# A change to a kernel

A Trainium2 kernel in Tile. Each change is traced through the code before it is run; then its result is given, and at the end why.

## The inputs

The reference program's inputs, by name, type and shape:

~~~text
L0_attn_x: float32 [2, 4096, 256]
L0_attn_time_mix_k: float32 [256]
L0_attn_time_mix_v: float32 [256]
L0_attn_time_mix_r: float32 [256]
L0_attn_W_k: float32 [256, 256]
L0_attn_W_v: float32 [256, 256]
L0_attn_W_r: float32 [256, 256]
L0_attn_W_o: float32 [256, 256]
L0_attn_time_decay: float32 [256]
L0_attn_time_first: float32 [256]
L0_ffn_w1_w: float32 [1024, 256]
L0_ffn_w1_s: float32 [1024]
L0_ffn_w2_w: float32 [1024, 256]
L0_ffn_w2_s: float32 [1024]
L0_ffn_h1_w: float32 [1024, 1024]
L0_ffn_h1_s: float32 [1024]
L0_ffn_h2_w: float32 [1024, 1024]
L0_ffn_h2_s: float32 [1024]
L0_ffn_w3_w: float32 [256, 1024]
L0_ffn_w3_s: float32 [256]
~~~

## The kernel

This version passes the check below.

~~~python
from contextlib import ExitStack
import concourse.bass as bass
import concourse.tile as tile
from concourse import mybir
from concourse._compat import with_exitstack
F32 = mybir.dt.float32
F32R = mybir.dt.float32r
AF = mybir.ActivationFunctionType
ALU = mybir.AluOpType
P = 128
B, T, D, HID = 2, 4096, 256, 1024
TS = 512
ND = D // P
NH = HID // P
NT = T // TS
PIECE = 512
LN_EPS = 1e-5
NEG_CLAMP = -30.0
WKV_EPS = 1e-9
LOG_ZERO = -3.0e38
MK, MV, MR, DECAY, FIRST, S3 = (ND * n for n in range(6))
S1, S2, SH1, SH2 = (6 * ND + NH * n for n in range(4))
NVEC = 6 * ND + 4 * NH
@with_exitstack
def tile_rwkv_block(
    ctx: ExitStack,
    tc: tile.TileContext,
    x: bass.AP,
    vecs: bass.AP,
    w_attn: bass.AP,
    w1: bass.AP,
    w2: bass.AP,
    h1: bass.AP,
    h2: bass.AP,
    w3: bass.AP,
    out: bass.AP,
):
    nc = tc.nc
    flags = ctx.enter_context(tc.tile_pool(name="flags", bufs=1))
    with ExitStack() as inner:
        inexact = split_block(inner, tc, flags, x, vecs, w_attn, w1, w2, h1, h2, w3, out)
    count = nc.values_load(inexact, min_val=0, max_val=1)
    with tc.If(count > 0):
        with ExitStack() as inner:
            general_block(inner, tc, x, vecs, w_attn, w1, w2, h1, h2, w3, out)
def split_block(ctx, tc, flags, x, vecs, w_attn, w1, w2, h1, h2, w3, out):
    nc = tc.nc
    tensor, vector, scalar = nc.tensor, nc.vector, nc.scalar
    const = ctx.enter_context(tc.tile_pool(name="const", bufs=1))
    xpool = ctx.enter_context(tc.tile_pool(name="x", bufs=3))
    wide = ctx.enter_context(tc.tile_pool(name="wide", bufs=4))
    one = ctx.enter_context(tc.tile_pool(name="one", bufs=1))
    tmp = ctx.enter_context(tc.tile_pool(name="tmp", bufs=3))
    hid = ctx.enter_context(tc.tile_pool(name="hid", bufs=16))
    stream = ctx.enter_context(tc.tile_pool(name="stream", bufs=3))
    dram = ctx.enter_context(tc.tile_pool(name="dram", bufs=1, space=bass.MemoryType.DRAM))
    ps_attn = ctx.enter_context(tc.tile_pool(name="ps_attn", bufs=3, space=bass.MemoryType.PSUM))
    ps_sum = ctx.enter_context(tc.tile_pool(name="ps_sum", bufs=1, space=bass.MemoryType.PSUM))
    ps_ffn = ctx.enter_context(tc.tile_pool(name="ps_ffn", bufs=4, space=bass.MemoryType.PSUM))
    tiles = [(b, n) for b in range(B) for n in range(NT)]
    def hbm(t, b, n):
        return t[b, :, n * TS : (n + 1) * TS].rearrange("(h p) t -> p h t", p=P)
    def parts(i):
        n = 2 if i == 0 else 1
        return [slice(k * TS // n, (k + 1) * TS // n) for k in range(n)]
    def load_x(i):
        x_sb = xpool.tile([P, ND, TS], F32, tag="x", name="x_sb")
        queues = {0: (nc.sync, nc.scalar), 1: (nc.scalar,)}.get(i, (nc.gpsimd,))
        for p, queue in zip(parts(i), queues):
            queue.dma_start(out=x_sb[:, :, p], in_=hbm(x, *tiles[i])[:, :, p])
        return x_sb
    loaded = {i: load_x(i) for i in range(2)}
    vec = const.tile([P, NVEC], F32, name="vec")
    nc.sync.dma_start(out=vec, in_=vecs)
    wa_sb = const.tile([P, 4, ND, D], F32, name="wa_sb")
    nc.sync.dma_start(out=wa_sb, in_=w_attn)
    w1_sb = const.tile([P, ND, HID], F32R, name="w1_sb")
    w2_sb = const.tile([P, ND, HID], F32R, name="w2_sb")
    h1_sb = const.tile([P, NH, HID], F32R, name="h1_sb")
    w3_sb = const.tile([P, NH, D], F32R, name="w3_sb")
    h2_hbm = dram.tile([NH, P, NH, P], F32R, name="h2_hbm")
    for sb, src in ((w1_sb, w1), (w2_sb, w2), (h1_sb, h1)):
        nc.gpsimd.dma_start(out=sb, in_=src)
    for f in range(NH):
        nc.gpsimd.dma_start(out=h2_hbm[f], in_=h2[:, :, f * P : (f + 1) * P])
    nc.gpsimd.dma_start(out=w3_sb, in_=w3)
    eps = const.tile([P, 1], F32, name="eps")
    vector.memset(eps, LN_EPS)
    root = const.tile([P, 1], F32, name="root")
    def load_sqrt_table():
        return scalar.activation(root, eps, AF.Sqrt)
    load_sqrt_table()
    mean_w = const.tile([P, P], F32, name="mean_w")
    vector.memset(mean_w, 1.0 / D)
    mean_wr = const.tile([P, P], F32R, name="mean_wr")
    scalar.activation(mean_wr, mean_w, AF.Copy)
    unmix = const.tile([P, 3 * ND], F32, name="unmix")
    vector.tensor_scalar(unmix, vec[:, 0 : 3 * ND], -1.0, 1.0, ALU.mult, ALU.add)
    prev = const.tile([P, ND, 1], F32, name="prev")
    log_max = const.tile([P, ND], F32, name="log_max")
    numer = const.tile([P, ND], F32, name="numer")
    pieces = []
    for sb, src in ((w1_sb, w1), (w2_sb, w2), (h1_sb, h1), (w3_sb, w3)):
        n = src.shape[1] * src.shape[2] // PIECE
        sb, src = (t.rearrange("p a b -> p (a b)") for t in (sb, src))
        pieces += [(sb[:, k * PIECE : (k + 1) * PIECE], src[:, k * PIECE : (k + 1) * PIECE]) for k in range(n)]
    rounded = const.tile([P, len(pieces) + NH * (NH * P // PIECE)], F32, name="rounded")
    found = iter(range(rounded.shape[1]))
    def compare(kept, given, shape):
        raw = tmp.tile(shape, F32, tag="full", name="raw")
        nc.gpsimd.dma_start(out=raw, in_=given)
        j = next(found)
        vector.scalar_tensor_tensor(
            raw, raw, 1.0, kept.bitcast(F32), ALU.mult, ALU.not_equal, accum_out=rounded[:, j : j + 1]
        )
    def col(base, j):
        return vec[:, base + j : base + j + 1]
    def product(psum, weights, src):
        n = len(src)
        for c in range(n):
            tensor.matmul(psum, weights(c), src[c], start=c == 0, stop=c == n - 1)
    def split_product(psum, weights, src):
        n = len(src)
        for c in range(n):
            hi, lo = src[c]
            tensor.matmul(psum, weights(c), hi, start=c == 0, stop=False)
            tensor.matmul(psum, weights(c), lo, start=False, stop=c == n - 1)
    def split(hi, lo, full):
        scalar.activation(hi, full, AF.Copy)
        marks["split"] = vector.tensor_tensor(lo, full, hi.bitcast(F32), ALU.subtract)
    def average(psum, both, busy):
        if busy:
            pieces = one.tile([P, 2, TS], F32R, tag="sums", name="sums")
            split(pieces[:, 0, :], pieces[:, 1, :], both)
            split_product(psum, lambda c: mean_wr, [(pieces[:, 0, :], pieces[:, 1, :])])
        else:
            tensor.matmul(psum, mean_w, both, start=True, stop=True)
    def column_mean(src, mean, tag, parts, busy):
        both = one.tile([P, TS], F32, tag=tag, name="both")
        for p in parts:
            vector.tensor_tensor(both[:, p], src[:, 0, p], src[:, 1, p], ALU.add)
            average(mean[:, p], both[:, p], busy)
    def layernorm(src, mean, xc, tag, parts, busy):
        for p in parts:
            for h in range(ND):
                vector.tensor_tensor(xc[:, h, p], src[:, h, p], mean[:, p], ALU.subtract)
        yield
        sq = wide.tile([P, ND, TS], F32, tag="wide", name="sq")
        var = ps_sum.tile([P, TS], F32, tag="ps", name="var")
        rstd = one.tile([P, TS], F32, tag=tag, name="rstd")
        for p in parts:
            scalar.activation(sq[:, :, p], xc[:, :, p], AF.Square)
            marks["sq"] = vector.tensor_tensor(sq[:, 0, p], sq[:, 0, p], sq[:, 1, p], ALU.add)
            average(var[:, p], sq[:, 0, p], busy)
        for p in parts:
            scalar.activation(rstd[:, p], var[:, p], AF.Sqrt, bias=eps)
        yield
        for p in parts:
            vector.reciprocal(rstd[:, p], rstd[:, p])
            for h in range(ND):
                vector.tensor_tensor(xc[:, h, p], xc[:, h, p], rstd[:, p], ALU.mult)
        yield
    def wkv(h, k, v, r, y, parts, first):
        w, u = col(DECAY, h), col(FIRST, h)
        lm = one.tile([P, TS + 1], F32, tag="lm", name="lm")
        num = one.tile([P, TS + 1], F32, tag="num", name="num")
        if first:
            vector.memset(lm[:, 0:1], LOG_ZERO)
            vector.memset(num[:, 0:1], 0.0)
        else:
            vector.tensor_copy(lm[:, 0:1], log_max[:, h : h + 1])
            vector.tensor_copy(num[:, 0:1], numer[:, h : h + 1])
        def after(p):
            return slice(p.start + 1, p.stop + 1)
        sc = one.tile([P, 2, TS], F32, tag="sc", name="sc")
        so = one.tile([P, 2, TS], F32, tag="so", name="so")
        for p in parts:
            vector.tensor_tensor_scan(
                lm[:, after(p)], w.to_broadcast([P, p.stop - p.start]), k[:, p], lm[:, p.start : p.start + 1],
                ALU.add, ALU.max,
            )
            vector.scalar_tensor_tensor(sc[:, 1, p], lm[:, p], w, k[:, p], ALU.add, ALU.subtract)
            vector.tensor_scalar(sc[:, 0, p], sc[:, 1, p], NEG_CLAMP, 0.0, ALU.max, ALU.min)
            vector.tensor_scalar(sc[:, 1, p], sc[:, 1, p], 0.0, -NEG_CLAMP, ALU.max, ALU.min)
            scalar.activation(sc[:, 0, p], sc[:, 0, p], AF.Exp)
            scalar.activation(sc[:, 1, p], sc[:, 1, p], AF.Exp, scale=-1.0)
            vector.scalar_tensor_tensor(so[:, 1, p], k[:, p], u, lm[:, p], ALU.add, ALU.subtract)
            vector.tensor_scalar(so[:, 1, p], so[:, 1, p], NEG_CLAMP, -NEG_CLAMP, ALU.max, ALU.min)
        vector.tensor_copy(log_max[:, h : h + 1], lm[:, TS:])
        for p in parts:
            scalar.activation(so[:, 0, p], so[:, 1, p], AF.Sigmoid, scale=-1.0)
            marks["sigmoid"] = scalar.activation(so[:, 1, p], so[:, 1, p], AF.Sigmoid)
            scalar.activation(r[:, p], r[:, p], AF.Sigmoid)
        yield
        for p in parts:
            vector.tensor_tensor(sc[:, 1, p], sc[:, 1, p], v[:, p], ALU.mult)
            vector.tensor_tensor_scan(
                num[:, after(p)], sc[:, 0, p], sc[:, 1, p], num[:, p.start : p.start + 1], ALU.mult, ALU.add
            )
        vector.tensor_copy(numer[:, h : h + 1], num[:, TS:])
        yield
        for p in parts:
            vector.tensor_tensor(so[:, 0, p], so[:, 0, p], num[:, p], ALU.mult)
            vector.tensor_tensor(so[:, 1, p], so[:, 1, p], v[:, p], ALU.mult)
            vector.tensor_tensor(so[:, 0, p], so[:, 0, p], so[:, 1, p], ALU.add)
            vector.tensor_tensor(y[:, h, p], so[:, 0, p], r[:, p], ALU.mult)
        yield
    def normalise(i):
        x_sb = loaded.pop(i)
        if i + 1 < len(tiles) and i > 0:
            loaded[i + 1] = load_x(i + 1)
        pool, tag = (ps_ffn, "pf") if i == 1 else (ps_sum, "ps")
        mean = pool.tile([P, TS], F32, tag=tag, name="mean")
        column_mean(x_sb, mean, "rstd2" if i == 1 else "rstd1", parts(i), i > 0)
        if i == 1:
            yield
        xn = one.tile([P, ND, TS + 1], F32, tag="xn", name="xn")
        if tiles[i][1] == 0:
            vector.memset(xn[:, :, 0:1], 0.0)
        else:
            vector.tensor_copy(xn[:, :, 0:1], prev)
        yield from layernorm(x_sb, mean, xn[:, :, 1:], "rstd1", parts(i), i > 0)
        vector.tensor_copy(prev, xn[:, :, TS:])
        normal[i] = (x_sb, xn)
    def attention(i):
        first, ps_of = tiles[i][1] == 0, parts(i)
        x_sb, xn = normal.pop(i)
        mixed = []
        for m in range(3):
            mx = wide.tile([P, ND, TS], F32, tag="wide", name="mx")
            for p in ps_of:
                for h in range(ND):
                    j = m * ND + h
                    if i == 0:
                        scalar.activation(mx[:, h, p], xn[:, h, p], AF.Copy, scale=unmix[:, j : j + 1])
                    else:
                        vector.tensor_scalar(mx[:, h, p], xn[:, h, p], unmix[:, j : j + 1], None, ALU.mult)
                    vector.scalar_tensor_tensor(
                        mx[:, h, p], xn[:, h, p.start + 1 : p.stop + 1], vec[:, j : j + 1], mx[:, h, p],
                        ALU.mult, ALU.add,
                    )
            mixed.append(mx)
            yield
        y = wide.tile([P, ND, TS], F32, tag="wide", name="y")
        for h in range(ND):
            kvr = []
            for m, name in enumerate("kvr"):
                pool, tag = (ps_ffn, "pf") if i == 0 and h and name != "r" else (ps_attn, "pa")
                ps = pool.tile([P, TS], F32, tag=tag, name="ps_" + name)
                for p in ps_of:
                    product(
                        ps[:, p],
                        lambda c, m=m: wa_sb[:, m, c, h * P : (h + 1) * P],
                        [mixed[m][:, c, p] for c in range(ND)],
                    )
                kvr.append(ps)
            yield
            yield from wkv(h, *kvr, y, ps_of, first)
        for h in range(ND):
            ps = ps_attn.tile([P, TS], F32, tag="pa", name="ps_o")
            for p in ps_of:
                product(
                    ps[:, p],
                    lambda c: wa_sb[:, 3, c, h * P : (h + 1) * P],
                    [y[:, c, p] for c in range(ND)],
                )
                vector.tensor_tensor(x_sb[:, h, p], x_sb[:, h, p], ps[:, p], ALU.add)
        yield
        if i == 0:
            with tc.issue_after(marks["sigmoid"].ins):
                load_sqrt_table()
        mean = ps_sum.tile([P, TS], F32, tag="ps", name="mean")
        column_mean(x_sb, mean, "rstd2", ps_of, i > 0)
        x2 = wide.tile([P, ND, TS], F32, tag="wide", name="x2")
        yield from layernorm(x_sb, mean, x2, "rstd2", ps_of, i > 0)
        x2_hi = one.tile([P, ND, TS], F32R, tag="x2_hi", name="x2_hi")
        x2_lo = one.tile([P, ND, TS], F32R, tag="x2_lo", name="x2_lo")
        for p in ps_of:
            split(x2_hi[:, :, p], x2_lo[:, :, p], x2[:, :, p])
        got[i] = (x_sb, [(x2_hi[:, c, :], x2_lo[:, c, :]) for c in range(ND)])
    def hidden():
        return (
            hid.tile([P, TS], F32R, tag="hi", name="hi"),
            hid.tile([P, TS], F32R, tag="lo", name="lo"),
        )
    def ffn(i, x1, x2):
        checks = pieces[2 * (i - 1) : 2 * i] if i > 0 else []
        ha = []
        for f in range(NH):
            fs = slice(f * P, (f + 1) * P)
            pa = ps_ffn.tile([P, TS], F32, tag="pf", name="pa")
            split_product(pa, lambda c: w1_sb[:, c, fs], x2)
            pb = ps_ffn.tile([P, TS], F32, tag="pf", name="pb")
            split_product(pb, lambda c: w2_sb[:, c, fs], x2)
            full = tmp.tile([P, TS], F32, tag="full", name="gated")
            scalar.activation(full, pa, AF.Silu, scale=col(S1, f))
            vector.scalar_tensor_tensor(full, pb, col(S2, f), full, ALU.mult, ALU.mult)
            hi, lo = hidden()
            split(hi, lo, full)
            ha.append((hi, lo))
            yield
        for layer, scales in enumerate((SH1, SH2)):
            src, ha = ha, []
            for f in range(NH):
                fs = slice(f * P, (f + 1) * P)
                if layer == 1:
                    block = stream.tile([P, NH, P], F32R, tag="h2", name="h2_sb")
                    nc.sync.dma_start(out=block.bitcast(F32), in_=h2_hbm[f].bitcast(F32))
                ps = ps_ffn.tile([P, TS], F32, tag="pf", name="ph")
                split_product(ps, lambda c: block[:, c, :] if layer else h1_sb[:, c, fs], src)
                hi, lo = hidden()
                scalar.activation(hi, ps, AF.Gelu, scale=col(scales, f))
                full = tmp.tile([P, TS], F32, tag="full", name="full")
                scalar.activation(full, ps, AF.Gelu, scale=col(scales, f))
                vector.tensor_tensor(lo, full, hi.bitcast(F32), ALU.subtract)
                ha.append((hi, lo))
                if layer == 0 and f % 4 == 0 and checks:
                    compare(*checks.pop(), [P, PIECE])
                if layer == 1 and i == f + 1:
                    n = PIECE // P
                    for c in range(0, NH, n):
                        compare(block[:, c : c + n, :], h2[:, c : c + n, fs], [P, n, P])
                yield
        for h in range(ND):
            ps = ps_ffn.tile([P, TS], F32, tag="pf", name="po")
            split_product(ps, lambda c: w3_sb[:, c, h * P : (h + 1) * P], ha)
            vector.scalar_tensor_tensor(
                x1[:, h, :], ps, col(S3, h), x1[:, h, :], ALU.mult, ALU.add
            )
            yield
        nc.gpsimd.dma_start(out=hbm(out, *tiles[i]), in_=x1)
    def run(steps):
        for _ in steps:
            pass
    normal, got, marks = {}, {}, {}
    here, second = normalise(0), normalise(1)
    for _ in range(2):
        next(here)
    with tc.issue_after(marks["sq"].ins):
        next(second)
    with tc.issue_after(marks["split"].ins):
        run(here)
    here = attention(0)
    for _ in range(3 + 4 * ND + 3):
        next(here)
    with tc.issue_after(marks["sq"].ins):
        next(second)
    run(here)
    with tc.issue_after(marks["split"].ins):
        next(second)
    for i in range(len(tiles)):
        ahead = attention(i + 1) if i + 1 < len(tiles) else iter(())
        further = normalise(i + 2) if i + 2 < len(tiles) else iter(())
        for step, _ in enumerate(ffn(i, *got.pop(i))):
            if step >= NH:
                next(ahead, None)
            if i == 0 and step % 2:
                next(second, None)
            if step > 2 * NH - 2 and step % 2:
                next(further, None)
        run(ahead)
        run(further)
    assert len(pieces) <= 2 * (len(tiles) - 1)
    total = flags.tile([P, 1], F32, name="total")
    vector.tensor_reduce(total, rounded, mybir.AxisListType.X, ALU.add)
    everywhere = ps_attn.tile([P, 1], F32, tag="pa", name="everywhere")
    tensor.matmul(everywhere, mean_w, total, start=True, stop=True)
    inexact = flags.tile([P, 1], mybir.dt.int32, name="inexact")
    vector.tensor_scalar(inexact, everywhere, 0.0, None, ALU.is_gt)
    return inexact[0:1, 0:1]
def general_block(
    ctx: ExitStack,
    tc: tile.TileContext,
    x: bass.AP,
    vecs: bass.AP,
    w_attn: bass.AP,
    w1: bass.AP,
    w2: bass.AP,
    h1: bass.AP,
    h2: bass.AP,
    w3: bass.AP,
    out: bass.AP,
):
    nc = tc.nc
    tensor, vector, scalar = nc.tensor, nc.vector, nc.scalar
    const = ctx.enter_context(tc.tile_pool(name="const", bufs=1))
    xpool = ctx.enter_context(tc.tile_pool(name="x", bufs=2))
    wide = ctx.enter_context(tc.tile_pool(name="wide", bufs=4))
    one = ctx.enter_context(tc.tile_pool(name="one", bufs=1))
    two = ctx.enter_context(tc.tile_pool(name="two", bufs=2))
    hid = ctx.enter_context(tc.tile_pool(name="hid", bufs=2))
    ps_attn = ctx.enter_context(tc.tile_pool(name="ps_attn", bufs=3, space=bass.MemoryType.PSUM))
    ps_ffn = ctx.enter_context(tc.tile_pool(name="ps_ffn", bufs=5, space=bass.MemoryType.PSUM))
    tiles = [(b, n) for b in range(B) for n in range(NT)]
    def hbm(t, b, n):
        return t[b, :, n * TS : (n + 1) * TS].rearrange("(h p) t -> p h t", p=P)
    def load_x(i):
        x_sb = xpool.tile([P, ND, TS], F32, tag="x", name="x_sb")
        nc.sync.dma_start(out=x_sb, in_=hbm(x, *tiles[i]))
        return x_sb
    loaded = {0: load_x(0)}
    vec = const.tile([P, NVEC], F32, name="vec")
    nc.sync.dma_start(out=vec, in_=vecs)
    wa_sb = const.tile([P, 4, ND, D], F32, name="wa_sb")
    nc.sync.dma_start(out=wa_sb, in_=w_attn)
    w1_sb = const.tile([P, ND, HID], F32, name="w1_sb")
    w2_sb = const.tile([P, ND, HID], F32, name="w2_sb")
    h1_sb = const.tile([P, NH, HID], F32, name="h1_sb")
    h2_sb = const.tile([P, NH, HID], F32, name="h2_sb")
    w3_sb = const.tile([P, NH, D], F32, name="w3_sb")
    for sb, src in ((w1_sb, w1), (w2_sb, w2), (h1_sb, h1), (h2_sb, h2), (w3_sb, w3)):
        nc.sync.dma_start(out=sb, in_=src)
    mean_w = const.tile([P, P], F32, name="mean_w")
    vector.memset(mean_w, 1.0 / D)
    eps = const.tile([P, 1], F32, name="eps")
    vector.memset(eps, LN_EPS)
    unmix = const.tile([P, 3 * ND], F32, name="unmix")
    vector.tensor_scalar(unmix, vec[:, 0 : 3 * ND], -1.0, 1.0, ALU.mult, ALU.add)
    prev = const.tile([P, ND, 1], F32, name="prev")
    log_max = const.tile([P, ND], F32, name="log_max")
    numer = const.tile([P, ND], F32, name="numer")
    def col(base, j):
        return vec[:, base + j : base + j + 1]
    def product(psum, weights, src):
        n = len(src)
        for c in range(n):
            tensor.matmul(psum, weights(c), src[c], start=c == 0, stop=c == n - 1)
    def layernorm(src, dst, xc):
        mean = ps_attn.tile([P, TS], F32, tag="pa", name="mean")
        product(mean, lambda c: mean_w, [src[:, h, :] for h in range(ND)])
        for h in range(ND):
            vector.tensor_tensor(xc[:, h, :], src[:, h, :], mean, ALU.subtract)
        yield
        sq = wide.tile([P, ND, TS], F32, tag="wide", name="sq")
        scalar.activation(sq, xc, AF.Square)
        var = ps_attn.tile([P, TS], F32, tag="pa", name="var")
        product(var, lambda c: mean_w, [sq[:, h, :] for h in range(ND)])
        rstd = one.tile([P, TS], F32, tag="rstd", name="rstd")
        scalar.activation(rstd, var, AF.Sqrt, bias=eps)
        yield
        vector.reciprocal(rstd, rstd)
        for h in range(ND):
            vector.tensor_tensor(dst[:, h, :], xc[:, h, :], rstd, ALU.mult)
        yield
    def wkv(h, k, v, r, y, first):
        w, u = col(DECAY, h), col(FIRST, h)
        lm = one.tile([P, TS + 1], F32, tag="lm", name="lm")
        num = one.tile([P, TS + 1], F32, tag="num", name="num")
        if first:
            vector.memset(lm[:, 0:1], LOG_ZERO)
            vector.memset(num[:, 0:1], 0.0)
        else:
            vector.tensor_copy(lm[:, 0:1], log_max[:, h : h + 1])
            vector.tensor_copy(num[:, 0:1], numer[:, h : h + 1])
        vector.tensor_tensor_scan(
            lm[:, 1:], w.to_broadcast([P, TS]), k, lm[:, 0:1], ALU.add, ALU.max
        )
        vector.tensor_copy(log_max[:, h : h + 1], lm[:, TS:])
        old, new = lm[:, :TS], lm[:, 1:]
        sc = two.tile([P, 2, TS], F32, tag="sc", name="sc")
        vector.scalar_tensor_tensor(sc[:, 0, :], old, w, new, ALU.add, ALU.subtract)
        vector.tensor_tensor(sc[:, 1, :], k, new, ALU.subtract)
        vector.tensor_scalar(sc, sc, NEG_CLAMP, None, ALU.max)
        scalar.activation(sc, sc, AF.Exp)
        peak = one.tile([P, TS], F32, tag="peak", name="peak")
        vector.scalar_tensor_tensor(peak, k, u, old, ALU.add, ALU.max)
        so = two.tile([P, 2, TS], F32, tag="sc", name="so")
        vector.tensor_tensor(so[:, 0, :], old, peak, ALU.subtract)
        vector.scalar_tensor_tensor(so[:, 1, :], k, u, peak, ALU.add, ALU.subtract)
        vector.tensor_scalar(so, so, NEG_CLAMP, None, ALU.max)
        scalar.activation(so, so, AF.Exp)
        yield
        vector.tensor_tensor(sc[:, 1, :], sc[:, 1, :], v, ALU.mult)
        vector.tensor_tensor_scan(
            num[:, 1:], sc[:, 0, :], sc[:, 1, :], num[:, 0:1], ALU.mult, ALU.add
        )
        vector.tensor_copy(numer[:, h : h + 1], num[:, TS:])
        den = one.tile([P, TS], F32, tag="den", name="den")
        vector.tensor_tensor(den, so[:, 0, :], so[:, 1, :], ALU.add)
        vector.tensor_scalar(den, den, WKV_EPS, None, ALU.add)
        yield
        vector.reciprocal(den, den)
        vector.tensor_tensor(so[:, 0, :], so[:, 0, :], num[:, :TS], ALU.mult)
        vector.tensor_tensor(so[:, 1, :], so[:, 1, :], v, ALU.mult)
        yield
        vector.tensor_tensor(so[:, 0, :], so[:, 0, :], so[:, 1, :], ALU.add)
        vector.tensor_tensor(so[:, 0, :], so[:, 0, :], den, ALU.mult)
        vector.tensor_tensor(y[:, h, :], so[:, 0, :], r, ALU.mult)
        yield
    def attention(i, got):
        first = tiles[i][1] == 0
        x_sb = loaded.pop(i)
        if i + 1 < len(tiles):
            loaded[i + 1] = load_x(i + 1)
        xn = one.tile([P, ND, TS + 1], F32, tag="xn", name="xn")
        if first:
            vector.memset(xn[:, :, 0:1], 0.0)
        else:
            vector.tensor_copy(xn[:, :, 0:1], prev)
        xc = wide.tile([P, ND, TS], F32, tag="wide", name="xc")
        yield from layernorm(x_sb, xn[:, :, 1:], xc)
        vector.tensor_copy(prev, xn[:, :, TS:])
        mixed = []
        for m in range(3):
            mx = wide.tile([P, ND, TS], F32, tag="wide", name="mx")
            for h in range(ND):
                j = m * ND + h
                part = one.tile([P, TS], F32, tag="part", name="part")
                vector.tensor_scalar(part, xn[:, h, :TS], unmix[:, j : j + 1], None, ALU.mult)
                vector.scalar_tensor_tensor(
                    mx[:, h, :], xn[:, h, 1:], vec[:, j : j + 1], part, ALU.mult, ALU.add
                )
            mixed.append([mx[:, h, :] for h in range(ND)])
            yield
        y = wide.tile([P, ND, TS], F32, tag="wide", name="y")
        for h in range(ND):
            kvr = []
            for m, name in enumerate("kvr"):
                ps = ps_attn.tile([P, TS], F32, tag="pa", name="ps_" + name)
                product(ps, lambda c, m=m: wa_sb[:, m, c, h * P : (h + 1) * P], mixed[m])
                sb = one.tile([P, TS], F32, tag=name, name=name)
                scalar.activation(sb, ps, AF.Sigmoid if name == "r" else AF.Copy)
                kvr.append(sb)
            yield
            yield from wkv(h, *kvr, y, first)
        x1 = two.tile([P, ND, TS], F32, tag="x1", name="x1")
        for h in range(ND):
            ps = ps_attn.tile([P, TS], F32, tag="pa", name="ps_o")
            product(
                ps,
                lambda c: wa_sb[:, 3, c, h * P : (h + 1) * P],
                [y[:, c, :] for c in range(ND)],
            )
            vector.tensor_tensor(x1[:, h, :], x_sb[:, h, :], ps, ALU.add)
        yield
        x2 = one.tile([P, ND, TS], F32, tag="x2", name="x2")
        yield from layernorm(x1, x2, x2)
        got[i] = (x1, x2)
    def ffn(i, x1, x2):
        src = [x2[:, c, :] for c in range(ND)]
        ha = hid.tile([P, NH, TS], F32, tag="hid", name="ha")
        for f in range(NH):
            fs = slice(f * P, (f + 1) * P)
            pa = ps_ffn.tile([P, TS], F32, tag="pf", name="pa")
            product(pa, lambda c: w1_sb[:, c, fs], src)
            pb = ps_ffn.tile([P, TS], F32, tag="pf", name="pb")
            product(pb, lambda c: w2_sb[:, c, fs], src)
            gate = two.tile([P, TS], F32, tag="gate", name="gate")
            scalar.activation(gate, pa, AF.Silu, scale=col(S1, f))
            vector.scalar_tensor_tensor(ha[:, f, :], pb, col(S2, f), gate, ALU.mult, ALU.mult)
            yield
        for weights, scales in ((h1_sb, SH1), (h2_sb, SH2)):
            src = [ha[:, c, :] for c in range(NH)]
            ha = hid.tile([P, NH, TS], F32, tag="hid", name="ha")
            for f in range(NH):
                ps = ps_ffn.tile([P, TS], F32, tag="pf", name="ph")
                product(ps, lambda c: weights[:, c, f * P : (f + 1) * P], src)
                scalar.activation(ha[:, f, :], ps, AF.Gelu, scale=col(scales, f))
                yield
        src = [ha[:, c, :] for c in range(NH)]
        for h in range(ND):
            ps = ps_ffn.tile([P, TS], F32, tag="pf", name="po")
            product(ps, lambda c: w3_sb[:, c, h * P : (h + 1) * P], src)
            vector.scalar_tensor_tensor(
                x1[:, h, :], ps, col(S3, h), x1[:, h, :], ALU.mult, ALU.add
            )
            yield
        nc.sync.dma_start(out=hbm(out, *tiles[i]), in_=x1)
    got = {}
    for _ in attention(0, got):
        pass
    for i in range(len(tiles)):
        ahead = attention(i + 1, got) if i + 1 < len(tiles) else iter(())
        for _ in ffn(i, *got.pop(i)):
            next(ahead, None)
        for _ in ahead:
            pass
def kernel(**inputs):
    import numpy as _np
    import concourse.bacc as _bacc
    import concourse.tile as _tile
    from concourse.bass_utils import run_bass_kernel_spmd as _run
    given = {k: _np.asarray(v) for k, v in inputs.items()}
    def vector(name):
        return given[name].reshape(-1, P).T
    def weights(name):
        w = given[name]
        return w.T.reshape(-1, P, w.shape[0]).transpose(1, 0, 2)
    arrays = {
        "x": given["L0_attn_x"].transpose(0, 2, 1),
        "vecs": _np.concatenate(
            [vector("L0_attn_time_" + n) for n in ("mix_k", "mix_v", "mix_r", "decay", "first")]
            + [vector(f"L0_ffn_{n}_s") for n in ("w3", "w1", "w2", "h1", "h2")],
            axis=1,
        ),
        "w_attn": _np.stack([weights("L0_attn_W_" + n) for n in "kvro"], axis=1),
    }
    for n in ("w1", "w2", "h1", "h2", "w3"):
        arrays[n] = weights(f"L0_ffn_{n}_w")
    arrays = {f"in_{n}": _np.ascontiguousarray(a) for n, a in arrays.items()}
    nc = _bacc.Bacc("TRN2", target_bir_lowering=False, num_devices=1)
    args = [nc.dram_tensor(n, a.shape, F32, kind="ExternalInput").ap() for n, a in arrays.items()]
    args.append(nc.dram_tensor("out", (B, D, T), F32, kind="ExternalOutput").ap())
    with _tile.TileContext(nc) as tc:
        tile_rwkv_block(tc, *args)
    r = _run(nc, [arrays], core_ids=[0])
    return _np.ascontiguousarray(_np.asarray(r.results[0]["out"]).transpose(0, 2, 1))
~~~

## The check

Each version is built for the chip and then run in the instruction-level simulator with its race detector on. The run must end, and the outputs must be finite and agree with the reference within bounds. A version can fail by a data race, a semaphore race, a deadlock, NaN or inf, wrong values, a read of memory that it has not written, or a refusal by the build. The simulator fills memory that was never written with NaN and refuses most reads of bytes that still belong to an earlier tile. Tile gives a tile its slot at its first write; tiles of one tag take their slots in the order in which the code first writes them, while other ready work may be reordered; a deadlock over slots is found when the kernel is built. The race detector takes semaphore waits and drains, with what follows from them, as order. Queue order serves between TensorE's matmuls and transposes, except in the row-tile case below; on another engine it does not order a compute instruction's write after an earlier compute instruction's read, whatever the distance. It also counts as data races, when nothing orders them, two engines on one PSUM bank and 32-partition quadrant, reads included; two matmuls from different row tiles of one tiling mode into one bank and quadrant; and two Pool instructions in which different Q7 cores both read or both write the same 16 partitions, the cores being counted from each operand's start partition. A wait on an engine's compute instruction covers its earlier compute instructions. Most reads of SBUF or PSUM bytes last written under another tensor's name are refused, padding included.

## Change 1, to the kernel above

~~~diff
--- before.py
+++ after.py
@@ -99,6 +99,14 @@
     prev = const.tile([P, ND, 1], F32, name="prev")
     log_max = const.tile([P, ND], F32, name="log_max")
     numer = const.tile([P, ND], F32, name="numer")
+    still = hid.tile([P, TS], F32R, tag="hi", name="still")
+    zeros = tmp.tile([P, TS], F32, tag="full", name="zeros")
+    vector.memset(zeros, 0.0)
+    vector.tensor_copy(still, zeros)
+    unread = ps_ffn.tile([P, TS], F32, tag="pf", name="unread")
+    def keep_warm(n):
+        for _ in range(n):
+            tensor.matmul(unread, still[:, 0:P], still, start=True, stop=True)
     pieces = []
     for sb, src in ((w1_sb, w1), (w2_sb, w2), (h1_sb, h1), (w3_sb, w3)):
         n = src.shape[1] * src.shape[2] // PIECE
@@ -124,23 +132,25 @@
         for c in range(n):
             hi, lo = src[c]
             tensor.matmul(psum, weights(c), hi, start=c == 0, stop=False)
-            tensor.matmul(psum, weights(c), lo, start=False, stop=c == n - 1)
+            last = tensor.matmul(psum, weights(c), lo, start=False, stop=c == n - 1)
+        return last
     def split(hi, lo, full):
-        scalar.activation(hi, full, AF.Copy)
+        marks["high"] = scalar.activation(hi, full, AF.Copy)
         marks["split"] = vector.tensor_tensor(lo, full, hi.bitcast(F32), ALU.subtract)
     def average(psum, both, busy):
         if busy:
             pieces = one.tile([P, 2, TS], F32R, tag="sums", name="sums")
             split(pieces[:, 0, :], pieces[:, 1, :], both)
-            split_product(psum, lambda c: mean_wr, [(pieces[:, 0, :], pieces[:, 1, :])])
-        else:
-            tensor.matmul(psum, mean_w, both, start=True, stop=True)
-    def column_mean(src, mean, tag, parts, busy):
+            return split_product(psum, lambda c: mean_wr, [(pieces[:, 0, :], pieces[:, 1, :])])
+        return tensor.matmul(psum, mean_w, both, start=True, stop=True)
+    def column_mean(src, mean, tag, parts, busy, pause=False):
         both = one.tile([P, TS], F32, tag=tag, name="both")
         for p in parts:
-            vector.tensor_tensor(both[:, p], src[:, 0, p], src[:, 1, p], ALU.add)
-            average(mean[:, p], both[:, p], busy)
-    def layernorm(src, mean, xc, tag, parts, busy):
+            marks["both"] = vector.tensor_tensor(both[:, p], src[:, 0, p], src[:, 1, p], ALU.add)
+            if pause:
+                yield
+            marks["mean"] = average(mean[:, p], both[:, p], busy)
+    def layernorm(src, mean, xc, tag, parts, busy, pause=False):
         for p in parts:
             for h in range(ND):
                 vector.tensor_tensor(xc[:, h, p], src[:, h, p], mean[:, p], ALU.subtract)
@@ -151,7 +161,9 @@
         for p in parts:
             scalar.activation(sq[:, :, p], xc[:, :, p], AF.Square)
             marks["sq"] = vector.tensor_tensor(sq[:, 0, p], sq[:, 0, p], sq[:, 1, p], ALU.add)
-            average(var[:, p], sq[:, 0, p], busy)
+            marks["var"] = average(var[:, p], sq[:, 0, p], busy)
+        if pause:
+            yield
         for p in parts:
             scalar.activation(rstd[:, p], var[:, p], AF.Sqrt, bias=eps)
         yield
@@ -211,7 +223,7 @@
             loaded[i + 1] = load_x(i + 1)
         pool, tag = (ps_ffn, "pf") if i == 1 else (ps_sum, "ps")
         mean = pool.tile([P, TS], F32, tag=tag, name="mean")
-        column_mean(x_sb, mean, "rstd2" if i == 1 else "rstd1", parts(i), i > 0)
+        yield from column_mean(x_sb, mean, "rstd2" if i == 1 else "rstd1", parts(i), i > 0, i == 1)
         if i == 1:
             yield
         xn = one.tile([P, ND, TS + 1], F32, tag="xn", name="xn")
@@ -219,7 +231,7 @@
             vector.memset(xn[:, :, 0:1], 0.0)
         else:
             vector.tensor_copy(xn[:, :, 0:1], prev)
-        yield from layernorm(x_sb, mean, xn[:, :, 1:], "rstd1", parts(i), i > 0)
+        yield from layernorm(x_sb, mean, xn[:, :, 1:], "rstd1", parts(i), i > 0, i == 0)
         vector.tensor_copy(prev, xn[:, :, TS:])
         normal[i] = (x_sb, xn)
     def attention(i):
@@ -270,9 +282,9 @@
             with tc.issue_after(marks["sigmoid"].ins):
                 load_sqrt_table()
         mean = ps_sum.tile([P, TS], F32, tag="ps", name="mean")
-        column_mean(x_sb, mean, "rstd2", ps_of, i > 0)
+        yield from column_mean(x_sb, mean, "rstd2", ps_of, i > 0)
         x2 = wide.tile([P, ND, TS], F32, tag="wide", name="x2")
-        yield from layernorm(x_sb, mean, x2, "rstd2", ps_of, i > 0)
+        yield from layernorm(x_sb, mean, x2, "rstd2", ps_of, i > 0, i == 0)
         x2_hi = one.tile([P, ND, TS], F32R, tag="x2_hi", name="x2_hi")
         x2_lo = one.tile([P, ND, TS], F32R, tag="x2_lo", name="x2_lo")
         for p in ps_of:
@@ -334,17 +346,27 @@
             pass
     normal, got, marks = {}, {}, {}
     here, second = normalise(0), normalise(1)
-    for _ in range(2):
-        next(here)
+    keep_warm(9)
+    next(here)
+    with tc.issue_after(marks["mean"].ins):
+        keep_warm(7)
+    next(here)
+    with tc.issue_after(marks["var"].ins):
+        keep_warm(17)
     with tc.issue_after(marks["sq"].ins):
         next(second)
-    with tc.issue_after(marks["split"].ins):
+    with tc.issue_after(marks["both"].ins):
         run(here)
     here = attention(0)
-    for _ in range(3 + 4 * ND + 3):
+    for _ in range(3 + 4 * ND + 2):
         next(here)
-    with tc.issue_after(marks["sq"].ins):
+    with tc.issue_after(marks["mean"].ins):
+        keep_warm(6)
+    with tc.issue_after(marks["both"].ins):
         next(second)
+    next(here)
+    with tc.issue_after(marks["var"].ins):
+        keep_warm(21)
     run(here)
     with tc.issue_after(marks["split"].ins):
         next(second)
~~~

### Trace

1. The hunks, in diff order.
- Setup: adds `still` (pool `hid`, tag "hi", 16 slots, F32R [128,512]), `zeros` (pool `tmp`, tag "full", 3 slots), `unread` (pool `ps_ffn`, tag "pf", 4 banks) and `keep_warm(n)`, which issues n matmuls into `unread`.
- `split_product` and `average` now return their last matmul; `split` also records `marks["high"]`.
- `column_mean` becomes a generator. It records `marks["both"]` and `marks["mean"]`, and with `pause` it yields between the add into `both` (pool `one`, 1 slot) and `average`.
- `layernorm` records `marks["var"]` and with `pause` yields before the Sqrt.
- `normalise` uses `yield from column_mean(..., i == 1)`, and pauses its layernorm for i == 0.
- `attention` uses `yield from column_mean` without a pause, and pauses its layernorm for i == 0.
- Driver: `keep_warm` calls of 9, 7, 17, 6 and 21; other `issue_after` marks; 13 trips of `next(here)` in place of 14; the second `next(second)` now sits after those 13.

2. `still` and `zeros`. `vector.memset(zeros, 0.0)` and then `vector.tensor_copy(still, zeros)` write every byte before the first matmul reads `still`. The copy writes an F32R tile from F32, so the values pass through a rounding write, as `lo` does. `still[:, 0:P]` is [128,128] stationary and `still` is [128,512] moving, giving a [128,512] fp32 output, which is one 2 KiB bank. These operands are legal for TensorE. No pool gains a slot, so SBUF does not grow.

3. Does `still` starve the tag "hi"? It holds 1 of 16 slots until `keep_warm(21)`, which is traced before any `hidden()` call. The first `hidden()` comes in `ffn(0)`, so the slot is free in code order by the time the sixteenth tile is wanted. This closes.

4. Does `unread` starve "pf"? It is live from `keep_warm(9)` to `keep_warm(21)`. Over that span the other "pf" tiles are the `mean` of `normalise(1)`, and `ps_k` and `ps_v` of attention(0) with h == 1. That makes 1 + 1 + 2 = 4 of 4 banks. Banks total 3 + 1 + 4 = 8. This fits exactly. All writes to `unread` are TensorE's, use full rows, carry `start=True`, and nobody reads them. The Trainium skill's PSUM page states that matmul writes land in issue order, so nothing races there.

5. Generators. `column_mean` now contains a `yield`, so a plain call would run nothing. Both callers, in `normalise` and `attention`, use `yield from`. With `pause=False` it yields nothing, so step counts change only for normalise(1). This closes.

6. Trips of normalise(0). The first `next(here)` runs column_mean (both parts) and the subtraction, stopping at layernorm's first yield; `marks["mean"]` is set. The second runs Square, the add and the `var` matmuls, stopping at the new pause; `marks["var"]` and `marks["sq"]` are set. Every mark is set before its use.

7. First `next(second)`, that is normalise(1). It pops x tile 1, loads x tile 2 (third of 3 "x" slots), makes `mean` in "pf", and calls column_mean with tag "rstd2", `parts(1)` of one slice and pause on. It runs
`marks["both"] = vector.tensor_tensor(both[:, p], src[:, 0, p], src[:, 1, p], ALU.add)`
and stops at `yield`. So tile `both` of normalise(1), call it B1, has taken the only "rstd2" slot (`one` has `bufs=1`). Its readers are the two instructions of `split` inside `average`, which have not been traced yet.

8. `run(here)` finishes normalise(0) behind `marks["both"]` = B1's add. It uses "rstd1" and `prev`, not "rstd2". B1's add needs only x tile 1. No cycle arises here.

9. Trips of attention(0). Yields: 3 from the mixes; then for each of 2 values of h, 1 after the products plus 3 in `wkv`, giving 8; then 1 after `ps_o`. That totals 12. The 13th `next(here)` issues the Sqrt table load, then
`yield from column_mean(x_sb, mean, "rstd2", ps_of, i > 0)`
with no pause, then the subtraction, and stops at layernorm's first yield. `range(3 + 4 * ND + 2)` is 13, so this column_mean is included. Its `both`, call it A0, is a new tile of tag "rstd2", first written here. `marks["both"]` is now A0's second add (i == 0 has two slices), and `marks["mean"]` is A0's mean matmul.

10. Can A0 get its slot? "rstd2" has one slot, B1 holds it, and B1 is released only after all its accessors. The remaining accessors come next:
`with tc.issue_after(marks["both"].ins): next(second)`
This resumes column_mean of normalise(1) at `average(mean[:, p], both[:, p], busy)` with busy true. `split` issues `scalar.activation(hi, full, AF.Copy)` and `vector.tensor_tensor(lo, full, hi.bitcast(F32), ALU.subtract)`, where `full` is B1.

11. Could the scheduler simply hoist those readers ahead of A0's add? The ScalarE copy could be hoisted: it runs on another engine than the mark, so it gets no edge. The subtraction runs on VectorE, the engine of `marks["both"]`, so it carries an edge behind A0's second add. The chain is then:
- A0's first add waits for the "rstd2" slot, hence for B1's release;
- B1's release waits for the subtraction reading B1;
- the subtraction waits for A0's second add;
- A0's second add writes A0, which has no slot until its first add gets one.
This is a closed cycle. No reordering removes it, since one side is a slot and the other an explicit edge.

12. Was it present before the change? Earlier the first `next(second)` ran the whole column_mean, `average` included, so B1's last reader was traced before A0 and none of its readers was queued behind A0. The new pause puts A0's first write between B1's write and its read.

13. Remaining places. After the third `next(second)` (xn and the subtraction), `ffn(0)` resumes it at steps 1, 3 and 5: sq/var/Sqrt, the reciprocal, then `prev` and `normal[1]`. attention(1) begins at step 8 and finds `normal[1]`. The tag "xn" is rewritten after attention(0)'s mixes are traced, so it is sound. `sums` is allocated after its earlier users. No further fault appears here.

14. Weighing. The operands, banks and marks hold. The "rstd2" cycle is certain on every schedule and is met when the build allocates slots, before any simulated instruction runs. The forecast is a deadlock over the single "rstd2" slot between normalise(1)'s paused `both` and attention(0)'s `both`.

Verdict before the run: it deadlocks (chance of passing: 4 in 100).

### Result

The version deadlocked.

~~~text
DeadlockException: Deadlock detected!
Tile h2_sb_949 (needed by I-950, InstDMACopy from kernel.py::320) is waiting for a slot of tag 'h2' of pool 'stream' (bufs=3); all of that tag's slots are held by h2_sb_838, h2_sb_881, h2_sb_920.
Tile lm_863 (needed by I-865, InstTensorCopy from kernel.py::183) is waiting for a slot of tag 'lm' (without tag= or offset=, a tile's tag is its name) of pool 'one' (bufs=1); all of that tag's slots are held by lm_721.
Tile x_sb_824 (needed by I-825, InstDMACopy from kernel.py::70) is waiting for a slot of tag 'x' of pool 'x' (bufs=3); all of that tag's slots are held by x_sb_189, x_sb_90, x_sb_93.
Tile num_864 (needed by I-866, InstTensorCopy from kernel.py::184) is waiting for a slot of tag 'num' (without tag= or offset=, a tile's tag is its name) of pool 'one' (bufs=1); all of that tag's slots are held by num_722.
Tile both_361 (needed by I-362, InstTensorTensor from kernel.py::149) is waiting for a slot of tag 'rstd2' of pool 'one' (bufs=1); all of that tag's slots are held by both_192.
If the tiles on a line above must be live at the same time, raise bufs= for their tag or give some of them another tag.
  line 626, in kernel: with _tile.TileContext(nc) as tc:
~~~

## Trying a fix

Steps 10 and 11 found this fault. both_361, needed by I-362, is attention(0)'s A0; both_192, holding the only "rstd2" slot, is normalise(1)'s paused B1. B1 needs a slot that attention(0)'s mean does not want. "x2_lo" is unused until later, so no new space is required.

~~~diff
--- before.py
+++ after.py
@@ -224,5 +224,5 @@
         pool, tag = (ps_ffn, "pf") if i == 1 else (ps_sum, "ps")
         mean = pool.tile([P, TS], F32, tag=tag, name="mean")
-        yield from column_mean(x_sb, mean, "rstd2" if i == 1 else "rstd1", parts(i), i > 0, i == 1)
+        yield from column_mean(x_sb, mean, "x2_lo" if i == 1 else "rstd1", parts(i), i > 0, i == 1)
         if i == 1:
             yield
~~~

B1 now waits in the "x2_lo" slot while A0 takes "rstd2". The subtraction that reads B1 is traced behind A0's second add and before attention(0) writes its own x2_lo, so both slots change hands in code order. B1 needs 2 KiB of a 4 KiB slot, so SBUF does not grow. The remaining risks are the mixed dtypes under one tag and a second slot cycle around `unread`, whose four "pf" banks fit exactly. Chance of passing: 87 in 100.

The patched version passed the check.

The pass bears out the "rstd2" cycle and shows that no second fault lay behind it, neither the feared cycle around `unread` nor one from mixed dtypes under "x2_lo"; the patched version was not run on a chip. The patch cures the fault for the check and keeps the pause, all the marks and all `keep_warm` calls. In return, `attention(0)`'s `x2_lo` must wait for B1's two readers, which are traced before it.

## Why change 1 failed

The rule is Tile's: a slot is freed only after every accessor of its tile, and the first writes of one tag keep code order. A last reader must therefore not be queued behind the tile that wants its slot.

In the original kernel the first `next(second)` ran `average` at once, behind `marks["sq"]`, so B1's last reader was traced before A0 existed. In the patched version the explicit edge remains but closes no cycle.

On a chip. The build stops while the instructions are being ordered, so no program exists and nothing reaches a chip.

The trace in hindsight. The forecast was right, and by the real cause. Step 11 decided it, building on steps 7, 9 and 10.

Step 5 is false in "so step counts change only for normalise(1)": `layernorm`'s own pause for `i == 0` also adds one yield to `normalise(0)` and one to `attention(0)`. Step 6 counts the first of these correctly, so nothing later depends on the slip. Step 8's "B1's add needs only x tile 1" leaves out the edge behind `marks["sq"]` that its `issue_after` block gives that add; the edge points to earlier work, so the step's conclusion stands.

Recounted: 3 + 8 + 1 = 12 yields before `attention(0)`'s `column_mean`, and `range(3 + 4 * ND + 2)` is 13; both agree with step 9. The "pf" count of 4 of 4 in step 4 holds, and the patched version's pass agrees with it and with step 13, which found no further fault.

To carry over. When a new `yield` separates a tile's write from its last read, check whether the tiles of the same tag first written in the gap need more slots than are free, and whether an `issue_after` edge or another dependency then queues that read behind the instructions of a tile that waits for the slot.
